# A change to a kernel

A Trainium2 kernel in raw Bass. Each change is traced through the code before it is run; then its result is given, and at the end why.

## The inputs

From the reference program:

~~~python
kernel_name = 'mk_xattn_ffn_d1_seqx_r4_8e2e26'
~~~

The reference program's inputs, by name, type and shape:

~~~text
x: float32 [4, 512, 256]
ctx_768: float32 [4, 512, 192]
L0_xattn_Wq: float32 [256, 256]
L0_xattn_bq: float32 [256]
L0_xattn_Wk: float32 [192, 256]
L0_xattn_bk: float32 [256]
L0_xattn_Wv: float32 [192, 256]
L0_xattn_bv: float32 [256]
L0_ffn_Wr: float32 [8, 256]
L0_ffn_W1: float32 [8, 1024, 256]
L0_ffn_b1: float32 [8, 1024]
L0_ffn_W2: float32 [8, 256, 1024]
L0_ffn_b2: float32 [8, 256]
~~~

## The kernel

This version passes the check below. Parts that the changes do not touch are left out, as marked.

~~~python
from contextlib import ExitStack
import concourse.bass as bass
from concourse import mybir
F32 = mybir.dt.float32
F16 = mybir.dt.float16
BF16 = mybir.dt.bfloat16
I32 = mybir.dt.int32
ALU = mybir.AluOpType
ACT = mybir.ActivationFunctionType
AX = mybir.AxisListType
P = 128
B, LQ, D = 4, 512, 256
LK, TXT = 512, 192
E, M = 8, 1024
EPS = 1e-5
SCALE = float(D) ** -0.5
QT = LQ // P
KT = LK // P
NT = B * QT
DC = D // P
MC = M // P
TXT2 = TXT - P
N = NT * P
ROW = D + 4
TR = P
REGION = TR + N
TILES = (2 * N + E * (TR - 1)) // TR
UNITS = 2 * E
RING = 3
EARLY = 9
EARLY_STEPS = 2 * LQ // TR
XR = 6
YR = 4
QUARTERS = 4
MQ = MC // QUARTERS
LAG = 2
HALVES = 2
MH = MC // HALVES
SUM_A = {0: 0, 1: 3, 2: 6}
SUM_B = {0: 1, 1: 4}
SUM_C = {0: 2, 1: 5, 2: 7}
def projection_order():
    def steps(name, b, count):
        return [(name, b, k) for k in range(count)]
    def sums(hook, b):
        return steps("sum", hook[b], 1) if b in hook else []
    order = steps("k", 0, DC) + steps("v", 0, KT) + steps("xt", 0, DC) + steps("q", 0, DC)
    for b in range(B):
        order += sums(SUM_A, b)
        if b:
            order += steps("x2t", b - 1, DC) + steps("logits", b - 1, 1)
        if b + 1 < B:
            order += steps("k", b + 1, DC) + sums(SUM_B, b) + steps("xt", b + 1, DC)
            order += steps("v", b + 1, KT) + steps("q", b + 1, DC) + sums(SUM_C, b)
        if b:
            order += steps("rank", b - 1, 1)
    order += steps("x2t", B - 1, DC) + steps("logits", B - 1, 1) + steps("rank", B - 1, 1)
    return {use: n for n, use in enumerate(order)}
def taken_by_vector(use, n):
    return use[0] == "rank" or (use[0] in ("v", "q") and n % 2 == 1)
def build(nc, x, ctxT, Wq, bq, Wk, bk, Wv, bv, WrT, W1T, b1, W2T, b2, rows, out):
    uses = projection_order()
    with ExitStack() as ctx:
        def psum(name, shape, dt=F32):
            return ctx.enter_context(nc.psum_tensor(name, shape, dt))
        def sem(name):
            return ctx.enter_context(nc.semaphore(name))
        def sb(name, shape, dt=F32, scope=ctx):
            return scope.enter_context(nc.sbuf_tensor(name, shape, dt))
        w1h = sb("w1h", [P, E, DC * M], F16)
        w1l = sb("w1l", [P, E, DC * M], F16)
        w2h = sb("w2h", [P, E, MC * D], F16)
        w2l = sb("w2l", [P, E, MC * D], F16)
        ident = sb("ident", [P, P])
        before = sb("before", [P, P], BF16)
# ... lines 76 to 82 left out
        steps = sb("steps", [P, N // TR])
# ... lines 84 to 90 left out
        up = sb("up", [P, UNITS, 2], I32)
# ... lines 92 to 104 left out
        def again_as(early, late):
            with ExitStack() as held:
                first = [sb(*a, scope=held) for a in early]
            return first, [sb(*a) for a in late]
        (wq_sb, wk_sb, wv_sb), (xs,) = again_as(
            [("wq_sb", [P, DC, D]), ("wk_sb", [P, 2, D]), ("wv_sb", [P, 2, D])],
            [("xs", [P, XR, 2, DC, TR], F16)])
        (staged,), (g, b2_sb, gh, gl) = again_as(
            [("staged", [P, RING, DC * M])],
            [("g", [P, 2, MC, TR]), ("b2_sb", [P, E, D]), ("gh", [P, 2, MC, TR], F16), ("gl", [P, 2, MC, TR], F16)])
        (probs,), (y2,) = again_as([("probs", [P, 2, LK])], [("y2", [P, YR, D])])
        (probsT,), (y1, _) = again_as([("probsT", [P, 2, KT, P])], [("y1", [P, 2, D]), ("y1_rest", [P, 2, D])])
        wr_sb = sb("wr_sb", [P, DC, E])
# ... lines 118 to 123 left out
        ctx_sb = w2l[:, E - 1, :].bitcast(F32).rearrange("p (c n) -> p c n", c=2)
# ... lines 125 to 128 left out
        v_sb = sb("v_sb", [P, KT, D])
# ... lines 130 to 139 left out
        lg = sb("lg", [P, QT, E])
# ... lines 141 to 148 left out
        place_sum = sb("place_sum", [P, 2, QT])
        chosen = sb("chosen", [P, QT, E], BF16)
        place = sb("place", [P, B, 2, QT], I32)
        early_space = w1l[:, E - 1, :].bitcast(F32)
        late_space = kT[:].rearrange("p c n -> p (c n)")
        late_space_2 = qT[:].rearrange("p c n -> p (c n)")
        proj = [psum(f"proj{i}", [P, 512]) for i in range(2)]
# ... lines 156 to 168 left out
        b2_in = sem("b2_in")
        zeros_set = sem("zeros_set")
        prep = sem("prep")
        consts = sem("consts")
        bqs_ready = sem("bqs_ready")
        b1q_ready = sem("b1q_ready")
        proj_full = sem("proj_full")
# ... lines 176 to 195 left out
        chosen_ready = sem("chosen_ready")
        gate_ready = sem("gate_ready")
        sent = [sem(f"sent{i}") for i in range(2)]
        staged_in = [sem(f"staged_in{i}") for i in range(RING)]
        squared = sem("squared")
        scale_ready = sem("scale_ready")
        high_ready = sem("high_ready")
        low_ready = sem("low_ready")
        chain = sem("chain")
        tables_ready = sem("tables_ready")
# ... lines 206 to 222 left out
        def bank_of(*use):
            return proj[uses[use] % 2]
        def unit_tiles(u):
            e = u // 2
            return (w1h[:, e, :], w1l[:, e, :]) if u % 2 == 0 else (w2h[:, e, :], w2l[:, e, :])
        def rows_landed(t):
            return 16 * (t // XR + 1)
        block = ctx.enter_context(nc.Block())
        @block.sync
        def _(sp):
            def load_unit(u):
                if u >= RING:
                    sp.wait_ge(low_ready, u - RING + 1)
                src = W1T[u // 2] if u % 2 == 0 else W2T[u // 2]
                c = DC if u % 2 == 0 else MC
                sp.dma_start(staged[:, u % RING, :].rearrange("p (c n) -> p c n", c=c),
                             src.rearrange("(c p) n -> p c n", p=P)).then_inc(staged_in[u % RING], 16)
            def load_ctx(b):
                if b:
                    sp.wait_ge(proj_full, uses["v", b - 1, KT - 1] + 1)
                sp.dma_start(ctx_sb[:, 0, :], ctxT[b, 0:P, :]).then_inc(ctx_in, 16)
                sp.dma_start(ctx_sb[0:TXT2, 1, :], ctxT[b, P:TXT, :]).then_inc(ctx_in, 16)
            sp.dma_start(wk_sb[:, 0, :], Wk[0:P, :]).then_inc(wk_in, 16)
            sp.dma_start(wk_sb[0:TXT2, 1, :], Wk[P:TXT, :]).then_inc(wk_in, 16)
            load_ctx(0)
            sp.dma_start(x_sb[:, 0, :, :], x[0].rearrange("(t p) d -> p t d", p=P)).then_inc(x_in[0], 16)
            sp.dma_start(wv_sb[:, 0, :], Wv[0:P, :]).then_inc(w_in, 16)
            sp.dma_start(wv_sb[0:TXT2, 1, :], Wv[P:TXT, :]).then_inc(w_in, 16)
            sp.dma_start(wq_sb[:], Wq.rearrange("(c p) n -> p c n", p=P)).then_inc(w_in, 16)
            sp.dma_start(x_sb[:, 1, :, :], x[1].rearrange("(t p) d -> p t d", p=P)).then_inc(x_in[1], 16)
            sp.dma_start(wr_sb[:], WrT.rearrange("(c p) n -> p c n", p=P)).then_inc(wr_in, 16)
            for u in range(RING):
                load_unit(u)
            load_ctx(1)
            for u in range(RING, UNITS):
                if u == 7:
                    load_ctx(2)
                if u == 13:
                    load_ctx(3)
                load_unit(u)
            def load_rows(t):
                if t >= XR:
                    sp.wait_ge(added, 16 * (t - XR + 1))
                first = sp.value_load(row_of[0:1, t:t + 1], min_val=0, max_val=E * REGION - TR)
                sp.dma_start_transpose(xs[:, t % XR].rearrange("p h c n -> p (h c) n"),
                                       rows_half[bass.ds(first, TR), 0:2 * D]).then_inc(xs_in[t % XR], 16)
                sp.dma_start(meta[:, t % XR, :], rows[bass.ds(first, TR), D:ROW]).then_inc(meta_in[t % XR], 16)
# ... lines 270 to 272 left out
            sp.wait_ge(proj_full, uses["q", B - 1, DC - 1] + 1)
            for t in range(XR):
                load_rows(t)
            sp.wait_ge(low_ready, UNITS - RING + 1)
            sp.dma_start(b2_sb[:], b2.partition_broadcast(P)).then_inc(b2_in, 16)
            for t in range(XR, EARLY):
                load_rows(t)
            sp.wait_ge(tables_ready, 2)
# ... lines 281 to 367 left out
        def _(pe):
            pe.wait_ge(wk_in, 32)
            def begin(use):
                n = uses[use]
                if n >= 2:
                    pe.wait_ge(proj_free[n % 2], n // 2)
                return proj[n % 2]
            def taken(use):
                pe.wait_ge(proj_free[uses[use] % 2], uses[use] // 2 + 1)
            part = [P, TXT2]
            def keys(b):
                pe.wait_ge(ctx_in, 32 * (b + 1))
                for c in range(DC):
                    bank = begin(("k", b, c))
                    for t in range(2):
                        i = nc.tensor.matmul(bank[:, 0:LK], wk_sb[0:part[t], t, c * P:(c + 1) * P],
                                             ctx_sb[0:part[t], t, :], start=(t == 0), stop=(t == 1))
                    i.then_inc(proj_full, 1)
            def values(b):
                for k in range(KT):
                    bank = begin(("v", b, k))
                    for t in range(2):
                        i = nc.tensor.matmul(bank[:, 0:D], ctx_sb[0:part[t], t, k * P:(k + 1) * P],
                                             wv_sb[0:part[t], t, :], start=(t == 0), stop=(t == 1))
                    i.then_inc(proj_full, 1)
            def turn_rows(name, b, src):
                for c in range(DC):
                    bank = begin((name, b, c))
                    for q in range(QT):
                        i = nc.tensor.transpose(bank[:, q * P:(q + 1) * P], src[:, q, c * P:(c + 1) * P], ident[:])
                    i.then_inc(proj_full, 1)
            def turn_x(b):
                pe.wait_ge(xn_ready, b + 1)
                turn_rows("xt", b, xn)
            def queries(b):
                taken(("xt", b, 0))
                taken(("xt", b, 1))
                for c in range(DC):
                    bank = begin(("q", b, c))
                    for t in range(DC):
                        i = nc.tensor.matmul(bank[:, 0:LQ], wq_sb[:, t, c * P:(c + 1) * P], normT[:, t, :],
                                             start=(t == 0), stop=(t == DC - 1))
                    i.then_inc(proj_full, 1)
            def scores(b, q):
                n = QT * b + q
                if q == 0:
                    taken(("q", b, 0))
                    taken(("q", b, 1))
                if n >= 2:
                    pe.wait_ge(p_ready, n - 1)
                for c in range(DC):
                    i = nc.tensor.matmul(s_ps[n % 2][:, 0:LK], qT[:, c, q * P:(q + 1) * P], kT[:, c, :],
                                         start=(c == 0), stop=(c == DC - 1))
                i.then_inc(s_full, 1)
            def turn_probs(b, q):
                n = QT * b + q
                pe.wait_ge(p_ready, n + 1)
                if n >= 2:
                    pe.wait_ge(pt_ready, n - 1)
                for k in range(KT):
                    i = nc.tensor.transpose(t_ps[n % 2][:, k * P:(k + 1) * P], probs[:, n % 2, k * P:(k + 1) * P], ident[:])
                i.then_inc(t_full, 1)
            def attend(b, q):
                n = QT * b + q
                pe.wait_ge(pt_ready, n + 1)
                if n >= 2:
                    pe.wait_ge(x2_ready, n - 1)
                for k in range(KT):
                    i = nc.tensor.matmul(o_ps[n % 2][:, 0:D], probsT[:, n % 2, k, :], v_sb[:, k, :],
                                         start=(k == 0), stop=(k == KT - 1))
                i.then_inc(o_full, 1)
            def turn_normal(b):
                pe.wait_ge(xn2_ready, b + 1)
                turn_rows("x2t", b, xn2[b])
# ... lines 442 to 450 left out
            def ranks(b):
                bank = begin(("rank", b, 0))
                pe.wait_ge(chosen_ready, b + 1)
                m = chosen[:].rearrange("p q e -> p (q e)")
                n = QT * E
                nc.tensor.matmul(bank[:, 0:n], before[:], m, start=True, stop=False, skip_group_check=True)
                for k in range(1, QT):
                    nc.tensor.matmul(bank[:, k * E:n], ones[:], m[:, 0:n - k * E], start=False, stop=False,
                                     skip_group_check=True)
                for k in range(QT):
                    i = nc.tensor.matmul(bank[:, n:n + E], ones[:], m[:, k * E:(k + 1) * E], start=False,
                                         stop=(k == QT - 1), skip_group_check=True)
                i.then_inc(proj_full, 1)
            def add_all(hook, b):
                if b not in hook:
                    return
                e = hook[b]
                pe.wait_ge(squared, 2 * e + 2)
                bank = begin(("sum", e, 0))
                nc.tensor.matmul(bank[:, 0:4], ones32[:], sq[:, 2 * e:2 * e + 2, :].rearrange("p u k -> p (u k)"),
                                 start=True, stop=True).then_inc(proj_full, 1)
            keys(0)
            pe.wait_ge(w_in, 48)
            values(0)
            pe.wait_ge(consts, 1)
            turn_x(0)
            queries(0)
            pe.wait_ge(wr_in, 16)
            pe.wait_ge(b1q_ready, 1)
            for b in range(B):
                last = b == B - 1
                scores(b, 0)
                scores(b, 1)
                add_all(SUM_A, b)
                if b:
                    turn_normal(b - 1)
                turn_probs(b, 0)
# ... lines 488 to 490 left out
                turn_probs(b, 1)
                attend(b, 0)
                scores(b, 3)
                turn_probs(b, 2)
                attend(b, 1)
                if not last:
                    keys(b + 1)
                turn_probs(b, 3)
                attend(b, 2)
                if not last:
                    add_all(SUM_B, b)
                    turn_x(b + 1)
                else:
                    ranks(b - 1)
                attend(b, 3)
                if not last:
                    values(b + 1)
                    queries(b + 1)
                    add_all(SUM_C, b)
                    if b:
                        ranks(b - 1)
            pe.wait_ge(tables_ready, 1)
            def expert(t):
                return pe.value_load(expert_of[0:1, t:t + 1], min_val=0, max_val=E - 1)
# ... lines 515 to 575 left out
        def _(act):
# ... lines 577 to 581 left out
            def take(use, out_ap, in_ap, bias=None, scale=1.0):
                n = uses[use]
                if taken_by_vector(use, n):
                    return
                act.wait_ge(proj_full, n + 1)
                if bias is None:
                    nc.scalar.activation(out_ap, in_ap, ACT.Copy, scale=scale).then_inc(proj_free[n % 2], 1)
                else:
                    nc.scalar.activation(out_ap, in_ap, ACT.Identity, bias=bias, scale=scale).then_inc(proj_free[n % 2], 1)
            def soft(b, q):
                n = QT * b + q
                act.wait_ge(max_ready, n + 1)
                if n >= 2:
                    act.wait_ge(t_full, n - 1)
                nc.scalar.activation(probs[:, n % 2, :], s_ps[n % 2][:, 0:LK], ACT.Exp, bias=negmax[:, n:n + 1],
                                     accum_out=rowsum[:, n:n + 1]).then_inc(p_ready, 1)
            def take_turned(b, q):
                n = QT * b + q
                act.wait_ge(t_full, n + 1)
                if n >= 2:
                    act.wait_ge(o_full, n - 1)
                nc.scalar.activation(probsT[:, n % 2, :, :].rearrange("p a b -> p (a b)"), t_ps[n % 2][:],
                                     ACT.Copy).then_inc(pt_ready, 1)
            def square(u):
                act.wait_ge(staged_in[u % RING], 16 * (u // RING + 1))
                if u == UNITS - 1:
                    act.wait_ge(proj_full, uses["v", B - 1, KT - 1] + 1)
                nc.scalar.activation(unit_tiles(u)[1].bitcast(BF16), staged[:, u % RING, :], ACT.Square,
                                     accum_out=sq[:, u, 0:1]).then_inc(squared, 1)
            def high(u):
                act.wait_ge(scale_ready, u // 2 + 1)
                if u == UNITS - 1:
                    act.wait_ge(rows_low, B - 1)
                nc.scalar.activation(unit_tiles(u)[0], staged[:, u % RING, :], ACT.Copy,
                                     scale=up[:, u, 0:1].bitcast(F32)).then_inc(high_ready, 1)
            def rows_hi(b):
                act.wait_ge(xn2_ready, b + 1)
                if b >= 2:
                    act.wait_ge(sent[b % 2], 32 * QT * (b // 2))
                if b == 0:
                    act.wait_ge(zeros_set, 16 * E)
                    act.wait_ge(spare_set, 16)
                nc.scalar.activation(send_half[b % 2][:, :, 0, :], xn2[b], ACT.Copy).then_inc(rows_high, 1)
            def exps(b):
                act.wait_ge(lz_ready, b + 1)
                nc.scalar.activation(ez[:], less_top[:], ACT.Exp).then_inc(ez_ready, 1)
            def keys(b):
                for c in range(DC):
                    take(("k", b, c), kT[:, c, :], bank_of("k", b, c)[:, 0:LK], bias=bk_sb[:, c:c + 1])
            def values(b):
                for k in range(KT):
                    take(("v", b, k), v_sb[:, k, :], bank_of("v", b, k)[:, 0:D])
            def queries(b):
                for c in range(DC):
                    take(("q", b, c), qT[:, c, :], bank_of("q", b, c)[:, 0:LQ], bias=bqs_sb[:, c:c + 1], scale=SCALE)
            def turned_rows(name, b):
                for c in range(DC):
                    take((name, b, c), normT[:, c, :], bank_of(name, b, c)[:])
# ... lines 640 to 645 left out
            def load_x(b):
                act.wait_ge(xn2_ready, b - 1)
                act.wait_ge(stored, 16 * (b - 1))
                act.dma_start(x_sb[:, b % 2, :, :], x[b].rearrange("(t p) d -> p t d", p=P)).then_inc(x_in[b % 2], 16)
            keys(0)
            values(0)
            turned_rows("xt", 0)
            act.wait_ge(bqs_ready, 1)
            queries(0)
            act.wait_ge(consts, 1)
            def take_logits(b):
                take(("logits", b, 0), lg[:].rearrange("p a b -> p (a b)"), bank_of("logits", b, 0)[:, 0:QT * E])
            def squares(e):
                square(2 * e)
                square(2 * e + 1)
            def highs(hook, b):
                if b in hook:
                    high(2 * hook[b])
                    high(2 * hook[b] + 1)
            squares(0)
            for b in range(B):
                last = b == B - 1
                soft(b, 0)
# ... lines 669 to 671 left out
                if b:
                    turned_rows("x2t", b - 1)
                take_turned(b, 0)
                if last:
                    high(UNITS - 1)
                highs(SUM_A, b)
                if b and not last:
                    load_x(b + 1)
                soft(b, 2)
                if b:
                    take_logits(b - 1)
                take_turned(b, 1)
                if b:
                    exps(b - 1)
                soft(b, 3)
                take_turned(b, 2)
                if b in SUM_B:
                    squares(SUM_B[b])
                elif not last:
                    square(2 * SUM_C[b])
                if not last:
                    keys(b + 1)
                take_turned(b, 3)
                if not last:
                    highs(SUM_B, b)
                    turned_rows("xt", b + 1)
                    if b in SUM_B:
                        squares(SUM_C[b])
                    values(b + 1)
                    if b not in SUM_B:
                        square(2 * SUM_C[b] + 1)
                    queries(b + 1)
                    rows_hi(b)
                    if b + 1 in SUM_A:
                        highs(SUM_C, b)
                        squares(SUM_A[b + 1])
                    else:
                        high(2 * SUM_C[b])
            def gelu_table():
                nc.scalar.activation(warm[:, 1:2], warm[:, 0:1], ACT.Gelu).then_inc(warmed, 1)
            gelu_table()
# ... lines 713 to 747 left out
        def _(dve):
            links = [0]
            def link(ins):
                links[0] += 1
                ins.then_inc(chain, 1)
                dve.wait_ge(chain, links[0])
# ... lines 754 to 762 left out
            def take(use, out_ap, in_ap, *ops):
                n = uses[use]
                if not taken_by_vector(use, n):
                    return
                dve.wait_ge(proj_full, n + 1)
                if ops:
                    nc.vector.tensor_scalar(out_ap, in_ap, *ops).then_inc(proj_free[n % 2], 1)
                else:
                    nc.vector.tensor_copy(out_ap, in_ap).then_inc(proj_free[n % 2], 1)
            def aggregate(which, b, ready, done):
                dve.wait_ge(ready, QT * (b + 1))
                for q in range(QT):
                    i = nc.vector.bn_aggr(mv[:, which, QT * b + q, :], stats[:, which, QT * b + q, :])
                link(i)
                tiles = slice(QT * b, QT * (b + 1))
                nc.vector.tensor_scalar(vare[:, which, tiles], mv[:, which, tiles, 1], EPS, None, ALU.add).then_inc(done, 1)
# ... lines 779 to 782 left out
            def ln1_moments(b):
                dve.wait_ge(x_in[b % 2], 16 * (b // 2 + 1))
                for q in range(QT):
                    nc.vector.bn_stats(stats[:, 0, QT * b + q, :], x_sb[:, b % 2, q, :]).then_inc(stats1_ready, 1)
                aggregate(0, b, stats1_ready, ln_var)
            def ln1_apply(b):
                dve.wait_ge(ln_rstd, b + 1)
                if b:
                    dve.wait_ge(proj_full, uses["xt", b - 1, 1] + 1)
                if b >= 2:
                    dve.wait_ge(proj_full, uses["x2t", b - 2, DC - 1] + 1)
                    dve.wait_ge(rows_low, b - 1)
                for q in range(QT):
                    i = normal(0, b, q, xn[:, q, :], x_sb[:, b % 2, q, :])
                i.then_inc(xn_ready, 1)
# ... lines 798 to 810 left out
            def row_max(b, q):
                n = QT * b + q
                dve.wait_ge(s_full, n + 1)
                nc.vector.tensor_reduce(negmax[:, n:n + 1], s_ps[n % 2][:, 0:LK], AX.X, ALU.max,
                                        negate=True).then_inc(max_ready, 1)
            def invert(b, q):
                n = QT * b + q
                dve.wait_ge(p_ready, n + 1)
                nc.vector.reciprocal(rowinv[:, n:n + 1], rowsum[:, n:n + 1]).then_inc(inv_ready, 1)
            def residual(b, q):
                n = QT * b + q
                dve.wait_ge(inv_ready, n + 1)
                dve.wait_ge(o_full, n + 1)
                dve.wait_ge(bv_added, n + 1)
                nc.vector.scalar_tensor_tensor(out=x_sb[:, b % 2, q, :], in0=o_ps[n % 2][:, 0:D], scalar=rowinv[:, n:n + 1],
                                               in1=x_sb[:, b % 2, q, :], op0=ALU.mult, op1=ALU.add).then_inc(x2_ready, 1)
                dve.wait_ge(x2_ready, n + 1)
                nc.vector.bn_stats(stats[:, 1, n, :], x_sb[:, b % 2, q, :]).then_inc(stats2_ready, 1)
            def scale(hook, b):
                if b not in hook:
                    return
                e = hook[b]
                n = uses["sum", e, 0]
                u = slice(2 * e, 2 * e + 2)
                dve.wait_ge(proj_full, n + 1)
                nc.vector.tensor_copy(total[:, u, :], proj[n % 2][:, 0:4].rearrange("p (u k) -> p u k", k=2)).then_inc(proj_free[n % 2], 1)
                dve.wait_ge(proj_free[n % 2], n // 2 + 1)
                nc.vector.tensor_scalar(bound[:, u, 0], total[:, u, 0], 2.0, 2.0 ** -100, ALU.mult, ALU.max)
                link(nc.vector.scalar_tensor_tensor(out=bound[:, u, 1], in0=total[:, u, 0], scalar=4.0 * D,
                                                    in1=total[:, u, 1], op0=ALU.mult, op1=ALU.add))
                link(nc.vector.tensor_scalar(power[:, u, :], bound[:, u, :].bitcast(I32), 24, None, ALU.logical_shift_right))
                link(nc.vector.tensor_scalar(down[:, u, :], power[:, u, :], 2.0 ** 23, 49 * 2.0 ** 23, ALU.mult, ALU.add))
                nc.vector.tensor_scalar(up[:, u, :], power[:, u, :], -2.0 ** 23, 205 * 2.0 ** 23, ALU.mult,
                                        ALU.add).then_inc(scale_ready, 1)
                if e == E - 1:
                    by_unit = down[:].rearrange("p (e k) c -> p e k c", k=2).bitcast(F32)
                    nc.vector.tensor_tensor(undo[:], by_unit[:, :, 0, 1], by_unit[:, :, 1, 0], ALU.mult)
            def low(u):
                dve.wait_ge(high_ready, u + 1)
                hi, lo = unit_tiles(u)
                nc.vector.scalar_tensor_tensor(out=lo, in0=staged[:, u % RING, :], scalar=up[:, u, 0:1].bitcast(F32),
                                               in1=hi, op0=ALU.mult, op1=ALU.subtract).then_inc(low_ready, 1)
            def wide(a):
                return a.unsqueeze(2).to_broadcast([P, QT, E])
# ... lines 855 to 859 left out
            def route_first(b):
                dve.wait_ge(lz_ready, b + 1)
                link(nc.vector.scalar_tensor_tensor(out=first_at[:], in0=less_top[:], scalar=0.0, in1=rank8[:],
                                                    op0=ALU.is_equal, op1=ALU.mult))
                link(nc.vector.tensor_reduce(first8[:], first_at[:], AX.X, ALU.max))
                link(nc.vector.tensor_tensor(first_one[:], rank8[:], wide(first8[:]), ALU.is_equal))
# ... lines 866 to 889 left out
            def route_places(b):
                n = uses["rank", b, 0]
                bank = proj[n % 2]
                dve.wait_ge(proj_full, n + 1)
                ahead = nextrow[:, b, :].unsqueeze(1).to_broadcast([P, QT, E])
                link(nc.vector.tensor_tensor(next_at[:], bank[:, 0:QT * E].rearrange("p (q e) -> p q e", e=E), ahead, ALU.add))
                nc.vector.tensor_tensor(nextrow[:, b + 1, :], bank[:, QT * E:QT * E + E], nextrow[:, b, :],
                                        ALU.add).then_inc(proj_free[n % 2], 1)
                nc.vector.tensor_tensor(place_of[:, 0], next_at[:], first_one[:], ALU.mult)
                link(nc.vector.tensor_tensor(place_of[:, 1], next_at[:], second_one[:], ALU.mult))
                link(nc.vector.tensor_reduce(place_sum[:], place_of[:], AX.X, ALU.add))
                nc.vector.tensor_copy(place[:, b, :, :], place_sum[:]).then_inc(gate_ready, 1)
            def keys(b):
                for c in range(DC):
                    take(("k", b, c), kT[:, c, :], bank_of("k", b, c)[:, 0:LK], bk_sb[:, c:c + 1], None, ALU.add)
            def values(b, chunks=range(KT)):
                for k in chunks:
                    take(("v", b, k), v_sb[:, k, :], bank_of("v", b, k)[:, 0:D])
            def queries(b):
                for c in range(DC):
                    take(("q", b, c), qT[:, c, :], bank_of("q", b, c)[:, 0:LQ], bq_sb[:, c:c + 1], SCALE, ALU.add, ALU.mult)
# ... lines 911 to 977 left out
            def late_tables_3():
# ... lines 979 to 985 left out
                nc.vector.tensor_tensor(row_of[:, late], start, region, ALU.add)
                link(nc.vector.tensor_tensor(again[:, late], offset, start, ALU.subtract))
                nc.vector.tensor_scalar(fresh[:, late], again[:, late], lane[:], None, ALU.is_le).then_inc(tables_ready, 1)
            def lows(hook, b):
                if b in hook:
                    low(2 * hook[b])
                    low(2 * hook[b] + 1)
            ln1_moments(0)
            set_out()
            dve.wait_ge(bk_in, 16)
            keys(0)
            ln1_apply(0)
            values(0)
            queries(0)
            for b in range(B - 1):
                row_max(b, 0)
                if b >= 2:
                    route_places(b - 2)
                row_max(b, 1)
                if b:
                    lows(SUM_C, b - 1)
                scale(SUM_A, b)
                row_max(b, 2)
                invert(b, 0)
                if b:
                    route_logits(b - 1)
                ln1_moments(b + 1)
                residual(b, 0)
                row_max(b, 3)
                invert(b, 1)
                keys(b + 1)
                ln1_apply(b + 1)
                lows(SUM_A, b)
                residual(b, 1)
                if b:
                    route_first(b - 1)
                scale(SUM_B, b)
                invert(b, 2)
                invert(b, 3)
                residual(b, 2)
                residual(b, 3)
                values(b + 1, (0, 1))
                aggregate(1, b, stats2_ready, ln2_var)
                lows(SUM_B, b)
                values(b + 1, (2, 3))
                if b:
                    route_second(b - 1)
                    route_gates(b - 1)
                ln2_apply(b)
                queries(b + 1)
                scale(SUM_C, b)
            b = B - 1
            row_max(b, 0)
            row_max(b, 1)
            route_places(b - 2)
            early_tables()
            row_max(b, 2)
            invert(b, 0)
# ... lines 1044 to 1122 left out
def kernel(x, ctx_768, L0_xattn_Wq, L0_xattn_bq, L0_xattn_Wk, L0_xattn_bk, L0_xattn_Wv, L0_xattn_bv,
# ... lines 1124 to 1146 left out
    args = [nc.dram_tensor(n, a.shape, mybir.dt.from_np(a.dtype), kind="ExternalInput").ap() for n, a in arrays.items()]
    out = nc.dram_tensor("out", (N + TR, D), F32, kind="ExternalOutput").ap()
    rows = nc.dram_tensor("rows", (E * REGION, ROW), F32).ap()
# ... lines 1150 to 1153 left out
~~~

## The check

Each version is built for the chip and then run in the instruction-level simulator with its race detector on. The run must end, and the outputs must be finite and agree with the reference within bounds. A version can fail by a data race, a semaphore race, a deadlock, NaN or inf, wrong values, a read of memory that it has not written, or a refusal by the build. The simulator fills memory that was never written with NaN and refuses most reads of bytes that still belong to an earlier tile. The race detector takes semaphore waits and drains, with what follows from them, as order. Queue order serves between TensorE's matmuls and transposes, except in the row-tile case below; on another engine it does not order a compute instruction's write after an earlier compute instruction's read, whatever the distance. It also counts as data races, when nothing orders them, two engines on one PSUM bank and 32-partition quadrant, reads included; two matmuls from different row tiles of one tiling mode into one bank and quadrant; and two Pool instructions in which different Q7 cores both read or both write the same 16 partitions, the cores being counted from each operand's start partition. A wait on an engine's compute instruction covers its earlier compute instructions. Most reads of SBUF or PSUM bytes last written under another tensor's name are refused, padding included.

## Change 1, to the kernel above

~~~diff
--- before.py
+++ after.py
@@ -36,28 +36,32 @@
 LAG = 2
 HALVES = 2
 MH = MC // HALVES
-SUM_A = {0: 0, 1: 3, 2: 6}
-SUM_B = {0: 1, 1: 4}
-SUM_C = {0: 2, 1: 5, 2: 7}
+STAGE_OF = (0, 1, 2, 3, 4, 0, 1, 2, 3, 4, 0, 1, 2, 4, 0, 1)
+LOW_ORDER = (0, 1, 2, 3, 4, 5, 6, 7, 8, 9, 10, 11, 13, 12, 14, 15)
+STAGES = 5
+SCALE_AT = {(-1, "start"): 0, (0, "middle"): 1, (0, "end"): 2, (1, "middle"): 3, (1, "end"): 4,
+            (2, "begin"): 5, (2, "late"): 6, (3, "begin"): 7}
+VW = 2
 def projection_order():
     def steps(name, b, count):
         return [(name, b, k) for k in range(count)]
-    def sums(hook, b):
-        return steps("sum", hook[b], 1) if b in hook else []
-    order = steps("k", 0, DC) + steps("v", 0, KT) + steps("xt", 0, DC) + steps("q", 0, DC)
+    def sums(b, hook):
+        return steps("sum", SCALE_AT[b, hook], 1) if (b, hook) in SCALE_AT else []
+    order = steps("k", 0, DC) + steps("v", 0, VW) + steps("xt", 0, DC) + sums(-1, "start") + steps("q", 0, DC)
     for b in range(B):
-        order += sums(SUM_A, b)
+        order += sums(b, "begin")
         if b:
             order += steps("x2t", b - 1, DC) + steps("logits", b - 1, 1)
+        order += sums(b, "middle")
         if b + 1 < B:
-            order += steps("k", b + 1, DC) + sums(SUM_B, b) + steps("xt", b + 1, DC)
-            order += steps("v", b + 1, KT) + steps("q", b + 1, DC) + sums(SUM_C, b)
+            order += steps("k", b + 1, DC) + sums(b, "late") + steps("xt", b + 1, DC) + sums(b, "end")
+            order += steps("v", b + 1, VW) + steps("q", b + 1, DC)
         if b:
             order += steps("rank", b - 1, 1)
     order += steps("x2t", B - 1, DC) + steps("logits", B - 1, 1) + steps("rank", B - 1, 1)
     return {use: n for n, use in enumerate(order)}
 def taken_by_vector(use, n):
-    return use[0] == "rank" or (use[0] in ("v", "q") and n % 2 == 1)
+    return use[0] in ("rank", "sum") or (use[0] in ("v", "q") and use[2] == 1)
 def build(nc, x, ctxT, Wq, bq, Wk, bk, Wv, bv, WrT, W1T, b1, W2T, b2, rows, out):
     uses = projection_order()
     with ExitStack() as ctx:
@@ -109,9 +113,9 @@
         (wq_sb, wk_sb, wv_sb), (xs,) = again_as(
             [("wq_sb", [P, DC, D]), ("wk_sb", [P, 2, D]), ("wv_sb", [P, 2, D])],
             [("xs", [P, XR, 2, DC, TR], F16)])
-        (staged,), (g, b2_sb, gh, gl) = again_as(
+        (staged,), (g, gh, gl, b2_sb) = again_as(
             [("staged", [P, RING, DC * M])],
-            [("g", [P, 2, MC, TR]), ("b2_sb", [P, E, D]), ("gh", [P, 2, MC, TR], F16), ("gl", [P, 2, MC, TR], F16)])
+            [("g", [P, 2, MC, TR]), ("gh", [P, 2, MC, TR], F16), ("gl", [P, 2, MC, TR], F16), ("b2_sb", [P, E, D])])
         (probs,), (y2,) = again_as([("probs", [P, 2, LK])], [("y2", [P, YR, D])])
         (probsT,), (y1, _) = again_as([("probsT", [P, 2, KT, P])], [("y1", [P, 2, D]), ("y1_rest", [P, 2, D])])
         wr_sb = sb("wr_sb", [P, DC, E])
@@ -149,7 +153,7 @@
         place_sum = sb("place_sum", [P, 2, QT])
         chosen = sb("chosen", [P, QT, E], BF16)
         place = sb("place", [P, B, 2, QT], I32)
-        early_space = w1l[:, E - 1, :].bitcast(F32)
+        early_space = g[:, 0].rearrange("p m n -> p (m n)")
         late_space = kT[:].rearrange("p c n -> p (c n)")
         late_space_2 = qT[:].rearrange("p c n -> p (c n)")
         proj = [psum(f"proj{i}", [P, 512]) for i in range(2)]
@@ -196,7 +200,7 @@
         chosen_ready = sem("chosen_ready")
         gate_ready = sem("gate_ready")
         sent = [sem(f"sent{i}") for i in range(2)]
-        staged_in = [sem(f"staged_in{i}") for i in range(RING)]
+        staged_in = [sem(f"staged_in{i}") for i in range(STAGES)]
         squared = sem("squared")
         scale_ready = sem("scale_ready")
         high_ready = sem("high_ready")
@@ -225,21 +229,34 @@
         def unit_tiles(u):
             e = u // 2
             return (w1h[:, e, :], w1l[:, e, :]) if u % 2 == 0 else (w2h[:, e, :], w2l[:, e, :])
+        stages = [staged[:, k, :] for k in range(RING)]
+        stages += [w[:, E - 2:E, :].rearrange("p e n -> p (e n)").bitcast(F32) for w in (w1h, w1l)]
+        def stage(u):
+            return stages[STAGE_OF[u]]
+        def loads(u):
+            return 16 * STAGE_OF[:u + 1].count(STAGE_OF[u])
+        def lows_to(u):
+            return LOW_ORDER.index(u) + 1
+        def junk(u):
+            if u == 12:
+                return w2h[:, E - 2, :]
+            return unit_tiles(u)[0 if u == UNITS - 2 else 1]
         def rows_landed(t):
             return 16 * (t // XR + 1)
         block = ctx.enter_context(nc.Block())
         @block.sync
         def _(sp):
             def load_unit(u):
-                if u >= RING:
-                    sp.wait_ge(low_ready, u - RING + 1)
+                if u >= STAGES:
+                    held = max(v for v in range(u) if STAGE_OF[v] == STAGE_OF[u])
+                    sp.wait_ge(low_ready, lows_to(held))
                 src = W1T[u // 2] if u % 2 == 0 else W2T[u // 2]
                 c = DC if u % 2 == 0 else MC
-                sp.dma_start(staged[:, u % RING, :].rearrange("p (c n) -> p c n", c=c),
-                             src.rearrange("(c p) n -> p c n", p=P)).then_inc(staged_in[u % RING], 16)
+                sp.dma_start(stage(u).rearrange("p (c n) -> p c n", c=c),
+                             src.rearrange("(c p) n -> p c n", p=P)).then_inc(staged_in[STAGE_OF[u]], 16)
             def load_ctx(b):
                 if b:
-                    sp.wait_ge(proj_full, uses["v", b - 1, KT - 1] + 1)
+                    sp.wait_ge(proj_full, uses["v", b - 1, VW - 1] + 1)
                 sp.dma_start(ctx_sb[:, 0, :], ctxT[b, 0:P, :]).then_inc(ctx_in, 16)
                 sp.dma_start(ctx_sb[0:TXT2, 1, :], ctxT[b, P:TXT, :]).then_inc(ctx_in, 16)
             sp.dma_start(wk_sb[:, 0, :], Wk[0:P, :]).then_inc(wk_in, 16)
@@ -249,17 +266,21 @@
             sp.dma_start(wv_sb[:, 0, :], Wv[0:P, :]).then_inc(w_in, 16)
             sp.dma_start(wv_sb[0:TXT2, 1, :], Wv[P:TXT, :]).then_inc(w_in, 16)
             sp.dma_start(wq_sb[:], Wq.rearrange("(c p) n -> p c n", p=P)).then_inc(w_in, 16)
+            for u in range(2):
+                load_unit(u)
             sp.dma_start(x_sb[:, 1, :, :], x[1].rearrange("(t p) d -> p t d", p=P)).then_inc(x_in[1], 16)
             sp.dma_start(wr_sb[:], WrT.rearrange("(c p) n -> p c n", p=P)).then_inc(wr_in, 16)
-            for u in range(RING):
+            for u in range(2, STAGES):
                 load_unit(u)
             load_ctx(1)
-            for u in range(RING, UNITS):
-                if u == 7:
+            for u in range(STAGES, UNITS):
+                if u == 10:
                     load_ctx(2)
                 if u == 13:
                     load_ctx(3)
                 load_unit(u)
+            sp.wait_ge(low_ready, lows_to(12))
+            sp.dma_start(b2_sb[:], b2.partition_broadcast(P)).then_inc(b2_in, 16)
             def load_rows(t):
                 if t >= XR:
                     sp.wait_ge(added, 16 * (t - XR + 1))
@@ -273,8 +294,6 @@
             sp.wait_ge(proj_full, uses["q", B - 1, DC - 1] + 1)
             for t in range(XR):
                 load_rows(t)
-            sp.wait_ge(low_ready, UNITS - RING + 1)
-            sp.dma_start(b2_sb[:], b2.partition_broadcast(P)).then_inc(b2_in, 16)
             for t in range(XR, EARLY):
                 load_rows(t)
             sp.wait_ge(tables_ready, 2)
@@ -384,11 +403,13 @@
                                              ctx_sb[0:part[t], t, :], start=(t == 0), stop=(t == 1))
                     i.then_inc(proj_full, 1)
             def values(b):
-                for k in range(KT):
-                    bank = begin(("v", b, k))
-                    for t in range(2):
-                        i = nc.tensor.matmul(bank[:, 0:D], ctx_sb[0:part[t], t, k * P:(k + 1) * P],
-                                             wv_sb[0:part[t], t, :], start=(t == 0), stop=(t == 1))
+                for v in range(VW):
+                    bank = begin(("v", b, v))
+                    for h in range(KT // VW):
+                        k = v * (KT // VW) + h
+                        for t in range(2):
+                            i = nc.tensor.matmul(bank[:, h * D:(h + 1) * D], ctx_sb[0:part[t], t, k * P:(k + 1) * P],
+                                                 wv_sb[0:part[t], t, :], start=(t == 0), stop=(t == 1))
                     i.then_inc(proj_full, 1)
             def turn_rows(name, b, src):
                 for c in range(DC):
@@ -461,10 +482,10 @@
                     i = nc.tensor.matmul(bank[:, n:n + E], ones[:], m[:, k * E:(k + 1) * E], start=False,
                                          stop=(k == QT - 1), skip_group_check=True)
                 i.then_inc(proj_full, 1)
-            def add_all(hook, b):
-                if b not in hook:
+            def add_all(b, hook):
+                if (b, hook) not in SCALE_AT:
                     return
-                e = hook[b]
+                e = SCALE_AT[b, hook]
                 pe.wait_ge(squared, 2 * e + 2)
                 bank = begin(("sum", e, 0))
                 nc.tensor.matmul(bank[:, 0:4], ones32[:], sq[:, 2 * e:2 * e + 2, :].rearrange("p u k -> p (u k)"),
@@ -474,14 +495,15 @@
             values(0)
             pe.wait_ge(consts, 1)
             turn_x(0)
+            pe.wait_ge(b1q_ready, 1)
+            add_all(-1, "start")
             queries(0)
             pe.wait_ge(wr_in, 16)
-            pe.wait_ge(b1q_ready, 1)
             for b in range(B):
                 last = b == B - 1
                 scores(b, 0)
                 scores(b, 1)
-                add_all(SUM_A, b)
+                add_all(b, "begin")
                 if b:
                     turn_normal(b - 1)
                 turn_probs(b, 0)
@@ -491,6 +513,7 @@
                 turn_probs(b, 1)
                 attend(b, 0)
                 scores(b, 3)
+                add_all(b, "middle")
                 turn_probs(b, 2)
                 attend(b, 1)
                 if not last:
@@ -498,15 +521,15 @@
                 turn_probs(b, 3)
                 attend(b, 2)
                 if not last:
-                    add_all(SUM_B, b)
+                    add_all(b, "late")
                     turn_x(b + 1)
                 else:
                     ranks(b - 1)
                 attend(b, 3)
                 if not last:
+                    add_all(b, "end")
                     values(b + 1)
                     queries(b + 1)
-                    add_all(SUM_C, b)
                     if b:
                         ranks(b - 1)
             pe.wait_ge(tables_ready, 1)
@@ -603,16 +626,20 @@
                 nc.scalar.activation(probsT[:, n % 2, :, :].rearrange("p a b -> p (a b)"), t_ps[n % 2][:],
                                      ACT.Copy).then_inc(pt_ready, 1)
             def square(u):
-                act.wait_ge(staged_in[u % RING], 16 * (u // RING + 1))
+                act.wait_ge(staged_in[STAGE_OF[u]], loads(u))
                 if u == UNITS - 1:
-                    act.wait_ge(proj_full, uses["v", B - 1, KT - 1] + 1)
-                nc.scalar.activation(unit_tiles(u)[1].bitcast(BF16), staged[:, u % RING, :], ACT.Square,
+                    act.wait_ge(proj_full, uses["v", B - 1, VW - 1] + 1)
+                if u == UNITS - 2:
+                    act.wait_ge(low_ready, lows_to(8))
+                nc.scalar.activation(junk(u).bitcast(BF16), stage(u), ACT.Square,
                                      accum_out=sq[:, u, 0:1]).then_inc(squared, 1)
             def high(u):
                 act.wait_ge(scale_ready, u // 2 + 1)
                 if u == UNITS - 1:
                     act.wait_ge(rows_low, B - 1)
-                nc.scalar.activation(unit_tiles(u)[0], staged[:, u % RING, :], ACT.Copy,
+                if u == 12:
+                    act.wait_ge(low_ready, lows_to(8))
+                nc.scalar.activation(unit_tiles(u)[0], stage(u), ACT.Copy,
                                      scale=up[:, u, 0:1].bitcast(F32)).then_inc(high_ready, 1)
             def rows_hi(b):
                 act.wait_ge(xn2_ready, b + 1)
@@ -629,8 +656,8 @@
                 for c in range(DC):
                     take(("k", b, c), kT[:, c, :], bank_of("k", b, c)[:, 0:LK], bias=bk_sb[:, c:c + 1])
             def values(b):
-                for k in range(KT):
-                    take(("v", b, k), v_sb[:, k, :], bank_of("v", b, k)[:, 0:D])
+                for v in range(VW):
+                    take(("v", b, v), v_sb[:, 2 * v:2 * v + 2, :].rearrange("p k d -> p (k d)"), bank_of("v", b, v)[:])
             def queries(b):
                 for c in range(DC):
                     take(("q", b, c), qT[:, c, :], bank_of("q", b, c)[:, 0:LQ], bias=bqs_sb[:, c:c + 1], scale=SCALE)
@@ -647,22 +674,18 @@
                 act.wait_ge(xn2_ready, b - 1)
                 act.wait_ge(stored, 16 * (b - 1))
                 act.dma_start(x_sb[:, b % 2, :, :], x[b].rearrange("(t p) d -> p t d", p=P)).then_inc(x_in[b % 2], 16)
+            def take_logits(b):
+                take(("logits", b, 0), lg[:].rearrange("p a b -> p (a b)"), bank_of("logits", b, 0)[:, 0:QT * E])
             keys(0)
+            act.wait_ge(consts, 1)
+            square(0)
             values(0)
             turned_rows("xt", 0)
+            square(1)
             act.wait_ge(bqs_ready, 1)
             queries(0)
-            act.wait_ge(consts, 1)
-            def take_logits(b):
-                take(("logits", b, 0), lg[:].rearrange("p a b -> p (a b)"), bank_of("logits", b, 0)[:, 0:QT * E])
-            def squares(e):
-                square(2 * e)
-                square(2 * e + 1)
-            def highs(hook, b):
-                if b in hook:
-                    high(2 * hook[b])
-                    high(2 * hook[b] + 1)
-            squares(0)
+            high(0)
+            high(1)
             for b in range(B):
                 last = b == B - 1
                 soft(b, 0)
@@ -672,9 +695,13 @@
                 if b:
                     turned_rows("x2t", b - 1)
                 take_turned(b, 0)
+                if b == 0:
+                    square(2)
+                if b == 2:
+                    high(10)
+                    high(11)
                 if last:
-                    high(UNITS - 1)
-                highs(SUM_A, b)
+                    high(14)
                 if b and not last:
                     load_x(b + 1)
                 soft(b, 2)
@@ -683,30 +710,60 @@
                 take_turned(b, 1)
                 if b:
                     exps(b - 1)
+                if b == 0:
+                    square(3)
+                if b == 1:
+                    square(7)
+                if b == 2:
+                    square(12)
+                    square(13)
+                if last:
+                    high(15)
                 soft(b, 3)
                 take_turned(b, 2)
-                if b in SUM_B:
-                    squares(SUM_B[b])
-                elif not last:
-                    square(2 * SUM_C[b])
+                if b == 0:
+                    high(2)
+                    square(4)
+                if b == 1:
+                    high(6)
+                    square(8)
                 if not last:
                     keys(b + 1)
                 take_turned(b, 3)
+                if b == 0:
+                    high(3)
+                if b == 1:
+                    high(7)
+                if b == 2:
+                    square(14)
                 if not last:
-                    highs(SUM_B, b)
                     turned_rows("xt", b + 1)
-                    if b in SUM_B:
-                        squares(SUM_C[b])
+                    if b == 0:
+                        square(5)
+                    if b == 1:
+                        square(9)
+                    if b == 2:
+                        high(13)
                     values(b + 1)
-                    if b not in SUM_B:
-                        square(2 * SUM_C[b] + 1)
+                    if b == 0:
+                        high(4)
+                    if b == 1:
+                        high(8)
+                    if b == 2:
+                        high(12)
                     queries(b + 1)
+                    if b == 0:
+                        high(5)
+                    if b == 1:
+                        high(9)
                     rows_hi(b)
-                    if b + 1 in SUM_A:
-                        highs(SUM_C, b)
-                        squares(SUM_A[b + 1])
-                    else:
-                        high(2 * SUM_C[b])
+                    if b == 0:
+                        square(6)
+                    if b == 1:
+                        square(10)
+                        square(11)
+                    if b == 2:
+                        square(15)
             def gelu_table():
                 nc.scalar.activation(warm[:, 1:2], warm[:, 0:1], ACT.Gelu).then_inc(warmed, 1)
             gelu_table()
@@ -826,10 +883,10 @@
                                                in1=x_sb[:, b % 2, q, :], op0=ALU.mult, op1=ALU.add).then_inc(x2_ready, 1)
                 dve.wait_ge(x2_ready, n + 1)
                 nc.vector.bn_stats(stats[:, 1, n, :], x_sb[:, b % 2, q, :]).then_inc(stats2_ready, 1)
-            def scale(hook, b):
-                if b not in hook:
+            def scale(b, hook):
+                if (b, hook) not in SCALE_AT:
                     return
-                e = hook[b]
+                e = SCALE_AT[b, hook]
                 n = uses["sum", e, 0]
                 u = slice(2 * e, 2 * e + 2)
                 dve.wait_ge(proj_full, n + 1)
@@ -846,9 +903,11 @@
                     by_unit = down[:].rearrange("p (e k) c -> p e k c", k=2).bitcast(F32)
                     nc.vector.tensor_tensor(undo[:], by_unit[:, :, 0, 1], by_unit[:, :, 1, 0], ALU.mult)
             def low(u):
-                dve.wait_ge(high_ready, u + 1)
+                dve.wait_ge(high_ready, lows_to(u))
+                if u == 12:
+                    dve.wait_ge(low_ready, lows_to(13))
                 hi, lo = unit_tiles(u)
-                nc.vector.scalar_tensor_tensor(out=lo, in0=staged[:, u % RING, :], scalar=up[:, u, 0:1].bitcast(F32),
+                nc.vector.scalar_tensor_tensor(out=lo, in0=stage(u), scalar=up[:, u, 0:1].bitcast(F32),
                                                in1=hi, op0=ALU.mult, op1=ALU.subtract).then_inc(low_ready, 1)
             def wide(a):
                 return a.unsqueeze(2).to_broadcast([P, QT, E])
@@ -902,9 +961,9 @@
             def keys(b):
                 for c in range(DC):
                     take(("k", b, c), kT[:, c, :], bank_of("k", b, c)[:, 0:LK], bk_sb[:, c:c + 1], None, ALU.add)
-            def values(b, chunks=range(KT)):
-                for k in chunks:
-                    take(("v", b, k), v_sb[:, k, :], bank_of("v", b, k)[:, 0:D])
+            def values(b):
+                for v in range(VW):
+                    take(("v", b, v), v_sb[:, 2 * v:2 * v + 2, :].rearrange("p k d -> p (k d)"), bank_of("v", b, v)[:])
             def queries(b):
                 for c in range(DC):
                     take(("q", b, c), qT[:, c, :], bank_of("q", b, c)[:, 0:LQ], bq_sb[:, c:c + 1], SCALE, ALU.add, ALU.mult)
@@ -986,25 +1045,25 @@
                 nc.vector.tensor_tensor(row_of[:, late], start, region, ALU.add)
                 link(nc.vector.tensor_tensor(again[:, late], offset, start, ALU.subtract))
                 nc.vector.tensor_scalar(fresh[:, late], again[:, late], lane[:], None, ALU.is_le).then_inc(tables_ready, 1)
-            def lows(hook, b):
-                if b in hook:
-                    low(2 * hook[b])
-                    low(2 * hook[b] + 1)
             ln1_moments(0)
             set_out()
             dve.wait_ge(bk_in, 16)
             keys(0)
             ln1_apply(0)
             values(0)
+            scale(-1, "start")
             queries(0)
+            low(0)
             for b in range(B - 1):
                 row_max(b, 0)
                 if b >= 2:
                     route_places(b - 2)
                 row_max(b, 1)
-                if b:
-                    lows(SUM_C, b - 1)
-                scale(SUM_A, b)
+                if b == 0:
+                    low(1)
+                if b == 1:
+                    low(5)
+                scale(b, "begin")
                 row_max(b, 2)
                 invert(b, 0)
                 if b:
@@ -1013,30 +1072,51 @@
                 residual(b, 0)
                 row_max(b, 3)
                 invert(b, 1)
-                keys(b + 1)
+                scale(b, "middle")
+                if b == 2:
+                    low(10)
                 ln1_apply(b + 1)
-                lows(SUM_A, b)
                 residual(b, 1)
+                if b == 0:
+                    low(2)
+                if b == 1:
+                    low(6)
+                if b == 2:
+                    low(11)
                 if b:
                     route_first(b - 1)
-                scale(SUM_B, b)
                 invert(b, 2)
                 invert(b, 3)
                 residual(b, 2)
+                scale(b, "late")
+                if b == 0:
+                    low(3)
+                if b == 1:
+                    low(7)
                 residual(b, 3)
-                values(b + 1, (0, 1))
                 aggregate(1, b, stats2_ready, ln2_var)
-                lows(SUM_B, b)
-                values(b + 1, (2, 3))
+                scale(b, "end")
                 if b:
                     route_second(b - 1)
+                values(b + 1)
+                if b:
                     route_gates(b - 1)
                 ln2_apply(b)
+                if b == 0:
+                    low(4)
+                if b == 1:
+                    low(8)
+                if b == 2:
+                    low(13)
                 queries(b + 1)
-                scale(SUM_C, b)
+                if b == 1:
+                    low(9)
+                if b == 2:
+                    low(12)
             b = B - 1
             row_max(b, 0)
             row_max(b, 1)
+            scale(b, "begin")
             route_places(b - 2)
             early_tables()
             row_max(b, 2)
~~~

### Trace

1. The diff in order.
 - Constants: the SUM tables become STAGE_OF, LOW_ORDER, STAGES=5, SCALE_AT, VW=2. `projection_order` and `taken_by_vector` follow, which sets proj bank parity.
 - The aliases over `staged` are reordered to g, gh, gl, b2_sb.
 - `early_space` moves from `w1l[:, E - 1, :]` to `g[:, 0]`.
 - `staged_in` grows to 5 semaphores. Stages 3 and 4 lie in w1h and w1l, experts 6 and 7. New helpers: `stage`, `loads`, `lows_to`, `junk`.
 - SP: loads by stage, ctx loads at u=10 and 13, b2 load earlier.
 - PE: values two per bank, `add_all` at new hooks.
 - ACT: square, high and values rescheduled. DVE: scale, low and values rescheduled.

2. Bytes of the alias region. `staged` is 3·2·1024·4 = 24576 bytes, 8192 a stage. g is 2·8·128·4 = 8192, so it covers stage 0 exactly. gh and gl take 4096 each, which is stage 1. b2_sb takes 8·256·4 = 8192, which is stage 2. `g[:, 0]` is 4096 bytes, the first half of stage 0. The old `early_space` was also 4096 bytes, so the size fits.

3. Tenants by STAGE_OF. Stage 0 holds units 0, 5, 10, 14; stage 1 holds 1, 6, 11, 15; stage 2 holds 2, 7, 12; stage 3 (w1h) holds 3, 8; stage 4 (w1l) holds 4, 9, 13. Counts: `loads(5)` = 32, `loads(14)` = 64, `loads(13)` = 48. Each semaphore has one load in flight, since the next load waits `lows_to(held)`, which follows the consuming square. No semaphore race shows here.

4. Does any square, high or low write over a live stage 3 or 4? Experts 6 and 7 begin at unit 12. `square(12)` puts junk in w2h[6], outside the stages, and `high(13)` rewrites it later. `square(14)` writes w1h[7] after `lows_to(8)` = 9, when stage 3 has had its last tenant. `high(12)` writes w1h[6] with the same wait. `low(12)` writes w1l[6] after `low(13)` has read stage 4, by `lows_to(13)` = 13. Those lines close it.

5. Do high and low counts agree? The ACT order is 0..9, 10, 11, 13, 12, 14, 15, the same as LOW_ORDER, so `high_ready >= lows_to(u)` names the right high. The visible lows run 0..11, 13, 12. `low(14)` and `low(15)` are not among the printed lines, so they sit in omitted Vector code after the loop, or inside an omitted function.

6. Could the squares and sums deadlock? Sum 3 at (1, middle) needs squared 8; `square(7)` stands before `soft(1, 3)`, and scores(1, 3) precedes the sum on PE. Sum 5 at (2, begin) needs 12, and squares 10 and 11 end b=1. Sum 6 at (2, late) needs 14, given in b=2 before soft(2, 3). Sum 7 at (3, begin) needs 16; `square(15)` ends b=2. The load of 14 waits `low(10)`, which needs `high(10)`, placed in b=2 before `square(14)`. No cycle is found.

7. Are PE order and `projection_order` the same? At b=1: x2t, logits, middle, k, xt, end, v, q, rank in both. At b=0 the start sum comes between xt and q in both. At b=2 begin leads and late sits between k and xt. They agree.

8. The paired values use `start` twice in one bank, for columns 0..255 and 256..511. The Trainium skill's PSUM page states that a first matmul clears bits, not data, across the bank. Group h=0 is finished when h=1 starts, so its sums stay. The output is 512 fp32, one bank. ACT takes v=0 and DVE v=1, each from its own bank parity and after `proj_full`. These takes rewrite v_sb only after values(b+1), issued behind attend(b, 3). That holds.

9. b2_sb sits on stage 2; its load waits `lows_to(12)` = 14, which covers the last reader of stage 2. That holds.

10. Who owns stage 0 while `early_space` is in use? On DVE at b=3 the printed order is `scale(b, "begin")`, `route_places(b - 2)`, `early_tables()`, `row_max(b, 2)`. The body of early_tables is left out. Its use of `early_space` follows from the name alone, but old correctness places that use relative to `low(14)`: the old space was w1l[7], the very output of `low(14)`, needed by the experts later. A scratch write after `low(14)` would have destroyed it, so scratch use came before `low(14)`. Those omitted lines are unchanged, so that order stays.

11. In the new version, unit 14 is in stage 0 at that time. The load waits only `lows_to(10)` = 11, met in b=2. `scale(3, "begin")` waits for sum 7, hence squared 16, hence `square(14)`; so unit 14 has landed before early_tables starts. Its remaining readers are `high(14)` on ACT, behind `take_turned(3, 0)` and `scale_ready` 8, and `low(14)` on DVE.

12. Is the scratch write ordered against `high(14)`? DVE raises `scale_ready` to 8 just before route_places and early_tables; ACT then reads stage 0 at its own pace. The printed DVE lines have no wait on `high_ready` 15 before `early_tables()`. A hidden wait there would not rescue the data anyway, as `low(14)` must still read stage 0 afterwards, and its bytes would then have been written as g. So the read by ACT and the write by DVE of the first 4096 bytes of stage 0 are unordered.

13. Weighing. Stages, counts, PSUM and the b2 move close. The fault is `early_space = g[:, 0]` over stage 0 while unit 14 is staged there. The earliest conflict is `high(14)` on ACT against the scratch writes on DVE, with nothing printed between them, on any schedule. The read of staged bytes last written as g, at `high(14)` or `low(14)`, is the second way it could be reported. The forecast is a data race, with the foreign-bytes refusal next. The remaining doubt is the omitted body of early_tables.

Verdict before the run: it fails with a data race (chance of passing: 8 in 100).

### Result

The version read memory that it had not written, or went out of bounds.

~~~text
RuntimeError: Attempt to read data for sbuf tensor staged (id: 45) accessed memory that's potentially conflicting with
  - g (line 73, 
~~~

## Trying a fix

Step 13 found this, in its second form: `staged`, id 45, is the tensor being read while unit 14 waits in stage 0; `g`, to which "line 73" belongs before the text is cut, is `early_space`. The scratch needs 4096 bytes free until `low(14)`: `w1l[:, E - 1, :]`.

~~~diff
--- before.py
+++ after.py
@@ -154,5 +154,5 @@
         chosen = sb("chosen", [P, QT, E], BF16)
         place = sb("place", [P, B, 2, QT], I32)
-        early_space = g[:, 0].rearrange("p m n -> p (m n)")
+        early_space = w1l[:, E - 1, :].bitcast(F32)
         late_space = kT[:].rearrange("p c n -> p (c n)")
         late_space_2 = qT[:].rearrange("p c n -> p (c n)")
~~~

The scratch leaves stage 0. Stage 4 last holds unit 13: `low(13)` waits for `high(13)`, and `low(12)` waits on Vector for `low(13)`, so both reads precede `early_tables()`. `square(14)` puts its junk in `w1h`, and `low(14)` likely still follows the scratch, as in the passing kernel. The size is equal. The main risk is a second fault in left-out lines, such as waits for the late tenants of the reordered `g`, `gh` and `gl`. Chance of passing: 77 in 100.

The patched version passed the check.

The pass confirms that moving `early_space` off `g` removes the refused read; the patched version was not run on a chip. It cures the fault and adds no wait. It gives up one line of the change, the scratch's move into `g`, and keeps the five stages and the new schedule. That `low(14)` still follows the scratch rests on left-out lines, as the forecast's "likely" says; the pass fits it. The message names only `g`, of which `early_space` is the half `g[:, 0]`; that the write was the scratch's follows from this pass, since no other line differs.

## Why change 1 failed

The check's text gives the rule that decides: most reads of bytes last written under another tensor's name are refused. Before the change the scratch was `w1l[:, E - 1, :]`, outside `staged`, and, by the order inferred in step 10, `low(14)` filled those bytes only later, so no staged unit was under the scratch. By the same order a chip would be harmed too by the failing version, since scratch values would stand where expert 7's W1 values belong (not run).

The trace in hindsight. Steps 10 to 12 reached the cause; step 13 ranked it wrongly. It called the unordered pair, scratch writes against `high(14)`, the first failure "on any schedule", and put the foreign-bytes refusal second.

Step 10 had already argued that the scratch use comes before `low(14)`, and step 12 that `low(14)` would then read bytes "written as g". Given that order, the refused read follows unless the race is reported first. The race rested on the left-out lines holding no wait between the scratch and `high(14)`; without one the pair is a race however the two fall, since the detector goes by waits. If `high(14)` ran late, its own read met g's bytes as well. Step 13 assumed that the unordered pair would be reported first, without setting it against this read.

The printed facts, with the order inferred in step 10, were enough: `again_as` lays `g` over `staged`, `STAGE_OF[14]` is 0, and the check refuses most reads of bytes last written under another name. Step 4 had also shown stage 4 free after `low(13)`, which is what lets the patched version use that place again.

To carry over. When scratch moves onto an alias of a staging buffer whose slots have been reassigned, list the unit still in that slot and its last reader; if that reader surely follows the scratch write, expect the checker's foreign-bytes refusal, unless a race is reported first.
